# A change to a kernel

A Trainium2 kernel in raw Bass. Each change is traced through the code before it is run; then its result is given, and at the end why.

## The inputs

From the reference program:

~~~python
kernel_name = 'mk_xattn_ffn_d2_seqx_r8_52f7ee'
~~~

The reference program's inputs, by name, type and shape:

~~~text
x: float32 [8, 256, 128]
ctx_1024: float32 [8, 256, 128]
mask_Bx1xSxS2_ik1: int32 [8, 1, 256, 256]
L0_xattn_Wq: float32 [128, 128]
L0_xattn_bq: float32 [128]
L0_xattn_Wk: float32 [128, 128]
L0_xattn_bk: float32 [128]
L0_xattn_Wv: float32 [128, 128]
L0_xattn_bv: float32 [128]
L0_xattn_Wo: float32 [128, 128]
L0_xattn_bo: float32 [128]
L0_ffn_w1: float32 [512, 128]
L0_ffn_conv_w: float32 [512, 1, 3]
L0_ffn_conv_b: float32 [512]
L0_ffn_w2: float32 [128, 512]
L1_xattn_Wq: float32 [128, 128]
L1_xattn_bq: float32 [128]
L1_xattn_Wk: float32 [128, 128]
L1_xattn_bk: float32 [128]
L1_xattn_Wv: float32 [128, 128]
L1_xattn_bv: float32 [128]
L1_xattn_Wo: float32 [128, 128]
L1_xattn_bo: float32 [128]
L1_ffn_router_w: float32 [8, 128]
L1_ffn_fc1_w: float32 [8, 512, 128]
L1_ffn_fc2_w: float32 [8, 128, 512]
~~~

## The kernel

This version passes the check below. Parts that the changes do not touch are left out, as marked.

~~~python
import numpy as np
import concourse.bass as bass
from concourse import mybir
from contextlib import ExitStack
F32 = mybir.dt.float32
F32R = mybir.dt.float32r
BF16 = mybir.dt.bfloat16
I32 = mybir.dt.int32
U32 = mybir.dt.uint32
ALU = mybir.AluOpType
ACT = mybir.ActivationFunctionType
AX = mybir.AxisListType
P = 128
DMA = 16
# ... lines 15 to 50 left out
def build(nc, inp, out):
    NB, S, D = inp["x"].shape
    NT = S // P
    H = 16
    DH = D // H
    SETS, HPS = 4, 4
    HR = P // HPS
    FF = inp["L0_ffn_w1"].shape[0]
    FC = FF // P
    E, EH, _ = inp["L1_ffn_fc1_w"].shape
    EC = EH // P
    GT = 4
    NTT = NB * NT
    NG = NTT // GT
    NTOK = NTT * P
    EARLY_B = NB - 3
    PACK, PACKS = 4, 4
    RING = PACK * PACKS
    EARLY = (EARLY_B * S * 2 // P - (E - 1)) // PACK * PACK
    TILES = NTOK * 2 // P + E - 1
    LATE = TILES - EARLY
    ROW = D + 2
    WR = 3
    SLOTS = ((E - 1) * NTT + TILES + RING - 1) // RING * RING * P
    QSCALE = float(1.0 / np.sqrt(np.float32(DH)))
    assert D == P and DH * H == D and SETS * HPS == H
    with ExitStack() as ctx:
        def sb(name, shape, dt=F32):
            return ctx.enter_context(nc.sbuf_tensor(name, shape, dt))
        def sem(name):
            return ctx.enter_context(nc.semaphore(name))
        ps = ctx.enter_context(nc.psum_tensor("ps", [P, 8, 512], F32))
        BANKS_S = (0, 1)
        BANKS_T = (2, 3, 4)
        BANK_O = (5, 6)
        BANK_M = 7
        BANK_W = (0, 1)
        BANK_X = (2, 3, 4)
# ... lines 89 to 96 left out
        ident = sb("ident", [P, P])
# ... lines 98 to 127 left out
        DA = DH + 1
# ... lines 129 to 149 left out
        r_x = sb("r_x", [P, S])
        bv_wide = r_x[:, :].rearrange("p (l m) -> p l m", l=2)
        rows = sb("rows", [P, 2, 2, NT, ROW])
# ... lines 153 to 156 left out
        r_log = [sb(f"r_log{r}", [P, NT, E]) for r in range(2)]
        r_top = sb("r_top", [P, NT, 8])
        r_idx = sb("r_idx", [P, NT, 8], U32)
        r_gap = sb("r_gap", [P, NT])
        r_pick = sb("r_pick", [P, 2, NT, E])
        r_member = [sb(f"r_member{r}", [P, NT, E], BF16) for r in range(2)]
        r_before = [sb(f"r_before{r}", [P, NT + 1, E], BF16) for r in range(2)]
# ... lines 164 to 170 stand in the diff
        t_limit = sb("t_limit", [1, 2, NTT])
        t_upto = sb("t_upto", [1, E, E])
        t_cmp = sb("t_cmp", [1, E, NTT])
        t_sums = sb("t_sums", [1, E, E])
        t_count = sb("t_count", [1, 2, E])
        t_end = sb("t_end", [1, 2, E])
        t_done = sb("t_done", [1, 3, E])
# ... lines 178 to 180 left out
        t_first = sb("t_first", [1, LATE])
        t_past = sb("t_past", [1, LATE, E - 1])
        t_prod = sb("t_prod", [1, LATE, E - 1])
        t_red = sb("t_red", [1, 2, LATE])
        t_tab = [sb(f"t_tab{w}", [1, 2, LATE], I32) for w in range(2)]
# ... lines 186 to 202 left out
        slots_dram = nc.dram_tensor("slots_dram", (SLOTS, ROW), F32).ap()
# ... lines 204 to 232 left out
        class Att:
            def __init__(self, n):
# ... lines 235 to 240 left out
                self.s_ps, self.s_max = s("s_ps"), s("s_max")
# ... lines 242 to 251 left out
                    return
                self.k_in, self.k_q = s("mask_in"), s("mask_q")
                self.kT_ps, self.kT_sb = s("maskT_ps"), s("maskT_sb")
                self.r_x, self.r_ps, self.r_log = s("router_x"), s("router_ps"), s("router_logits")
                self.r_top = s("router_top")
                self.r_member = s("router_member")
                self.r_gap, self.r_half, self.r_w = s("router_gap"), s("router_tanh"), s("router_weight")
# ... lines 259 to 265 stand in the diff
        h_ps, h_act = sem("h_ps"), sem("h_act")
        g_ps, g_stat, g_round, g_int = sem("g_ps"), sem("g_stat"), sem("g_round"), sem("g_int")
        gi_ps, gi_sb, fy_ps, fx_new = sem("gi_ps"), sem("gi_sb"), sem("fy_ps"), sem("fx_new")
        t_op, t_ready = sem("t_op"), sem("t_ready")
        landed = [sem(f"landed{s}") for s in range(PACKS)]
        y_out = [sem(f"y_out{s}") for s in range(PACKS)]
        m_xT_ps, m_xT_sb = sem("m_xT_ps"), sem("m_xT_sb")
# ... lines 273 to 278 left out
        def after(b, k):
            return not isinstance(b, int) or b > k
        def bodies(eng, body, part, between={}):
            if part == "head":
                body(-2, 0)
                return
            if part == "tail":
                body(NB + 1, 1)
                return
            if part in ("main 1", "rest 1"):
                for b in range(-1 if part == "main 1" else 0, NB):
# ... lines 290 to 300 left out
        def misc_bank(l, b):
            if l == 1 and isinstance(b, int) and b < 0:
                return BANKS_HEAD[b + 2]
            return BANK_M
# ... lines 305 to 311 left out
        def one(t, b):
            return t[:, bass.ds(b, 1)].rearrange("p o f -> p (o f)")
        def x_tiles(b):
            return x_res[:, bass.ds(b * NT, NT), :]
        def x_tile(b, i):
            return x_res[:, bass.ds(b * NT + i, 1), :].rearrange("p o d -> p (o d)")
# ... lines 318 to 324 left out
        def ln_stats(eng, s, b, produced):
# ... lines 326 to 330 left out
            if s is ln_f0 and b > 0:
# ... lines 332 to 340 left out
        def ln_apply(eng, s, b, add_bias=None):
# ... lines 342 to 347 left out
            if add_bias is not None:
# ... lines 349 to 369 left out
        def xn_transposes(eng, s, b, bank, col, ready):
            eng.wait_ge(*ready)
            for i in range(NT):
                last = eng.transpose(ps[:, bank, col + i * P:col + (i + 1) * P], xn[:, i, :], ident[:, :])
# ... lines 374 to 382 left out
        def max_loads(eng, a, b, r, half):
            eng.wait_ge(a.mT_sb, b * 2 + half + 1)
            for part in range(2):
                eng.dma_start(q_stack[r][part:part + (HPS - 1) * HR + 1:HR, 2 * half:2 * half + 2, :].bitcast(F32),
                              maxT[part * HPS:(part + 1) * HPS, half, :, :]).then_inc(a.m_in[half], DMA)
        def context_load(eng, a, b):
            eng.dma_start(ctx_in[:, :, :], inp["ctx_1024"][bass.ds(b, 1)].rearrange("o (i p) d -> p (o i) d", p=P)
                          ).then_inc(a.ctx_in, DMA)
        def mask_load(eng, a, b):
            m_src = inp["mask_Bx1xSxS2_ik1"][bass.ds(b, 1)]
            eng.dma_start(mask_in[:, :, :], m_src.rearrange("o u (i p) k -> p (o u i) k", p=P)).then_inc(a.k_in, DMA)
        def expert_load(eng, e):
            eng.dma_start(fc_raw[e % 4][:, 0, :].rearrange("p (c d) -> p c d", c=EC),
                          inp["L1_ffn_fc1_w"][e].rearrange("(c p) d -> p c d", p=P)).then_inc(fc_loaded[e % 4], DMA)
            eng.dma_start(fc_raw[e % 4][:, 1, :], inp["L1_ffn_fc2_w"][e]).then_inc(fc_loaded[e % 4], DMA)
        def in_packs(s):
            return len([j for j in range(TILES) if j // PACK % PACKS == s])
# ... lines 400 to 410 stand in the diff
            a = att[l]
            def body(b, r):
                if l == 1 and b == -2:
                    eng.wait_ge(att[0].cT_ps, NB)
                    context_load(eng, a, 0)
                    mask_load(eng, a, 0)
# ... lines 417 to 420 left out
                elif exists(b + 2) and after(b, -1 if l == 1 else -2):
# ... lines 422 to 432 left out
                if exists(b + 2):
                    eng.wait_ge(a.qk_lo, b + 3)
                    if after(b, -1):
# ... lines 436 to 456 left out
            bodies(eng, body, part, between)
        @block.sync
        def _(eng):
# ... lines 460 to 486 left out
            eng.dma_start(slots_dram.rearrange("(p t r) w -> p t (r w)", p=P, r=RING),
# ... lines 488 to 494 left out
            attention_sync(eng, 1, "main 1")
            def rows_load(j, first):
                g = j // PACK
                if g >= PACKS and j % PACK == 0:
                    eng.wait_ge(y_out[g % PACKS], g // PACKS * PACK * DMA)
                eng.dma_start(x_ring[:, j % RING, :], slots_dram[bass.ds(first, P), :]).then_inc(landed[g % PACKS], DMA)
# ... lines 501 to 514 stand in the diff
            for g in range(NG):
                eng.dma_start(y_back[:, g, :, :], y_src[:, :, g * GT * D:(g + 1) * GT * D]).then_inc(landed[g], DMA)
            dst = out.rearrange("b (i p) d -> p (b i) d", p=P)
            for g in range(NG):
                eng.wait_ge(y_added, 2 * g + 2)
                eng.dma_start(dst[:, g * GT:(g + 1) * GT, :], x_res[:, g * GT:(g + 1) * GT, :]).then_inc(out_stored, DMA)
            eng.wait_ge(out_stored, NG * DMA)
        def route_members(eng, t, r):
            a = att[1]
            eng.wait_ge(a.r_top, 3 * t + 3)
            eng.tensor_tensor(r_gap[:, :], r_top[:, :, 0], r_top[:, :, 1], ALU.subtract).then_inc(a.r_gap, 1)
            if after(t, 0):
                eng.wait_ge(a.rank_ps, t)
            eng.tensor_tensor(r_member[r][:, :, :], r_pick[:, 0, :, :], r_pick[:, 1, :, :], ALU.add).then_inc(a.r_member, 1)
            eng.tensor_copy(r_before[r][:, 0, :], r_before[1 - r][:, NT, :])
            eng.wait_ge(a.r_member, t * 3 + 1)
            eng.tensor_tensor(r_before[r][:, 1, :], r_before[1 - r][:, NT, :], r_member[r][:, 0, :], ALU.add
                              ).then_inc(a.r_member, 1)
            eng.wait_ge(a.r_member, t * 3 + 2)
            eng.tensor_tensor(r_before[r][:, 2, :], r_before[r][:, 1, :], r_member[r][:, 1, :], ALU.add
                              ).then_inc(a.r_member, 1)
# ... lines 536 to 542 stand in the diff
            eng.tensor_copy(rows[:, r, 1, :, 0:D], rows[:, r, 0, :, 0:D]).then_inc(a.rows, 1)
        def route_weights(eng, t, r):
            a = att[1]
            eng.wait_ge(a.r_half, t + 1)
            for k in range(2):
                last = eng.tensor_scalar(rows[:, r, k, :, D + 1], r_gap[:, :], (0.5, -0.5)[k], 0.5, ALU.mult, ALU.add)
            last.then_inc(a.r_w, 1)
        def route_slots(eng, t, r):
            a = att[1]
            eng.wait_ge(a.rank_sb, t + 1)
            eng.tensor_tensor(r_place[:, :, :], r_rank[:, 0:NT, :], e_base[:, None, :].to_broadcast([P, NT, E]), ALU.add
                              ).then_inc(a.slot, 1)
# ... lines 555 to 568 stand in the diff
                eng.wait_ge(zero_stored, 3 * DMA)
            eng.wait_ge(a.rows, t + 1)
            eng.wait_ge(a.r_w, t + 1)
            eng.wait_ge(a.slot, t * 7 + 7)
# ... lines 573 to 581 stand in the diff
            eng.indirect_dma_start(
                out=y_dram[:, :], out_offset=bass.IndirectOffsetOnAxis(ap=x_ring[:, slot, D:D + 1].bitcast(U32), axis=0),
                in_=x_ring[:, slot, 0:D], in_offset=None, bounds_check=2 * NTOK - 1, oob_is_err=False
            ).then_inc(y_out[j // PACK % PACKS], DMA)
        def moe_gpsimd(eng):
            route_members(eng, NB - 2, 0)
# ... lines 588 to 599 stand in the diff
        def attention_gpsimd(eng, l, part, between={}):
            a = att[l]
            s = (ln_a0, ln_a1)[l]
            def body(b, r):
                if l == 0 and exists(b - 2):
                    quantise_rows(eng, s, b - 2)
                if l == 1 and exists(b + 2):
                    hold(eng, a.k_in, (b + 3) * DMA)
                    if exists(b):
                        hold(eng, a.s_max, (b + 1) * 16)
# ... lines 610 to 614 left out
                if l == 1 and exists(b - 2):
                    route_members(eng, b - 2, r)
                if l == 1 and b == NB - 1:
                    route_weights(eng, b - 2, r)
                    route_slots(eng, b - 2, r)
                    ln_power(eng, s, b - 1)
                    rows_scatter(eng, b - 2, r, (0,))
                    row_copies(eng, b - 1, 1 - r)
                    rows_scatter(eng, b - 2, r, (1,))
# ... lines 624 to 626 left out
                if l == 1 and exists(b - 1):
                    row_copies(eng, b - 1, 1 - r)
                if exists(b + 1):
                    max_parts(b + 1, 1)
                if l == 1 and exists(b - 2):
                    route_weights(eng, b - 2, r)
                    route_slots(eng, b - 2, r)
                    rows_scatter(eng, b - 2, r)
            def max_parts(b, half):
                if after(b, 0):
                    eng.wait_ge(a.mT_ps, b * 2)
                hold(eng, a.s_max, b * 16 + half * 8 + 8)
                src = row_max[:, :, half * 8:half * 8 + 8].rearrange("p i (s j) -> p i s j", j=HPS)
                hi, lo = (max_split[:, :, half, :, part, :] for part in range(2))
# ... lines 641 to 643 left out
            bodies(eng, body, part, between)
        @block.gpsimd
        def _(eng):
            eng.memset(ident[:, :], 0.0).then_inc(const_ready, 1)
            eng.memset(zeros[:, :], 0.0).then_inc(const_ready, 1)
            eng.wait_ge(const_ready, 1)
            eng.affine_select(out=ident[:, :], in_=ident[:, :], compare_op=ALU.not_equal, fill=1.0, base=0,
# ... lines 651 to 704 left out
        def ffn_silu(eng, b, r):
            if after(b, 0):
# ... lines 707 to 711 left out
        def expert_copy(eng, u):
            eng.wait_ge(fc_ps, u + 1)
            eng.activation(experts[:, u * EC * P:(u + 1) * EC * P], ps[:, BANKS_E[u % 3], :], ACT.Copy).then_inc(fc_done, 1)
            if u % 2 == 1 and u // 2 + 4 < E:
                expert_load(eng, u // 2 + 4)
        def context_copy(eng, a, t, bank):
            eng.wait_ge(a.cT_ps, t + 1)
            eng.activation(ctxT[t % 2][:, :], ps[:, bank, 0:S], ACT.Copy).then_inc(a.cT_sb, 1)
        def high_parts(eng, l, bank):
            for w, bias in enumerate((bq[l], bk[l])):
                last = eng.activation(qk_parts[:, 4 * w:4 * w + 2, :],
                                      ps[:, bank, None, w * S:(w + 1) * S].to_broadcast([P, 2, S]),
                                      ACT.Identity, bias=bias[:, 0:1])
            last.then_inc(att[l].qk_hi, 1)
        def max_copy(eng, l, b, half):
            a = att[l]
            eng.wait_ge(a.mT_ps, b * 2 + half + 1)
            if after(b, 0):
# ... lines 730 to 732 left out
            bank = (BANK_M, BANK_O[0])[half]
            eng.activation(maxT[:, half, :, :].rearrange("p s q -> p (s q)"), ps[0:2 * HPS, bank, :],
                           ACT.Copy).then_inc(a.mT_sb, 1)
        def value_copy(eng, l, t):
# ... lines 737 to 742 left out
            eng.activation(v_heads[t % 2][:, :, :, 0:DH],
                           ps[:, BANK_M, 0:NT * D].rearrange("p (i h d) -> p i h d", i=NT, d=DH),
                           ACT.Copy).then_inc(a.v_sb, 1)
        def mask_copy(eng, t):
            a = att[1]
            eng.wait_ge(a.kT_ps, t + 1)
            eng.activation(mask_k[t % 2][:, :, :].rearrange("p k q -> p (k q)"), ps[:, BANK_M, :],
                           ACT.Copy, scale=-1.0 / MASK_A).then_inc(a.kT_sb, 1)
        def ffn_weight_copies(eng, k):
            eng.wait_ge(wT_ps, k + 2)
            bank = (BANK_X + BANK_O)[k]
# ... lines 754 to 757 left out
            eng.activation(dst, ps[:, bank, 0:dst.shape[-1]], ACT.Copy).then_inc(wT_sb, 1)
        def logits_copy(eng, t, r):
            a = att[1]
            eng.wait_ge(a.r_ps, t + 1)
            if after(t, 1):
                eng.wait_ge(a.r_top, 3 * (t - 1))
            eng.activation(r_log[r][:, :, :].rearrange("p i e -> p (i e)"), ps[:, BANK_M, 0:NT * E],
                           ACT.Copy).then_inc(a.r_log, 1)
        def gap_tanh(eng, t):
# ... lines 767 to 778 stand in the diff
            if after(t, 0):
                eng.wait_ge(a.slot, t * 7)
            if t == EARLY_B:
                eng.wait_ge(t_ready, 1)
            eng.activation(r_rank[:, :, :].rearrange("p n e -> p (n e)"), ps[:, BANK_M, S:S + (NT + 1) * E],
                           ACT.Copy).then_inc(a.rank_sb, 1)
        def attention_scalar(eng, l, part, between={}):
            a, at = att[l], AT[l]
            s = (ln_a0, ln_a1)[l]
            def body(b, r):
                for n in range(H):
                    if exists(b):
                        eng.wait_ge(a.t_ps, b * 16 + n + 1)
                        if n % HPS == 0 and (n >= 8 or after(b, 0)):
# ... lines 793 to 795 left out
                    if l == 0 and n == at["a_x"] and exists(b - 2):
                        eng.wait_ge(s.xT, b - 1)
                        eng.activation(one(xnT_all, b - 2), ps[:, BANK_M, 0:S], ACT.Copy).then_inc(s.xs, 1)
                    if l == 1 and n == at["a_log"] and exists(b - 2):
                        logits_copy(eng, b - 2, r)
                    if n == at["a_ctx"] and exists(b + 2):
                        eng.wait_ge(a.cT_ps, b + 3)
                        eng.activation(ctxT[r][:, :], ps[:, misc_bank(l, b), 0:S], ACT.Copy).then_inc(a.cT_sb, 1)
# ... lines 804 to 807 left out
                    if n == at["a_norm"] and exists(b - 1):
                        eng.wait_ge(a.nT_ps, b)
                        eng.activation(o_normT[:, :], ps[:, BANK_O[1], 0:S], ACT.Copy).then_inc(a.nT_sb, 1)
                    if n == at["a_v"] and exists(b + 1):
# ... lines 812 to 816 left out
                        eng.activation(v_heads[1 - r][:, :, :, 0:DH],
                                       ps[:, BANK_M, 0:NT * D].rearrange("p (i h d) -> p i h d", i=NT, d=DH),
                                       ACT.Copy).then_inc(a.v_sb, 1)
                    if n == at["a_qk"] and exists(b + 2):
                        eng.wait_ge(a.qk_ps, b + 3)
                        if after(b, -2):
# ... lines 823 to 834 left out
                        ffn_silu(eng, 0, 0)
                    if l == 1 and n == 12 and exists(b - 2):
                        gap_tanh(eng, b - 2)
                    if n == at["a_out0"] and exists(b):
                        out_copy(b, 0)
                    if n == at["a_max0"] and exists(b + 1):
                        max_copy(eng, l, b + 1, 0)
# ... lines 842 to 848 stand in the diff
                eng.wait_ge(a.pv, b * 4 + 2 * half + 2)
                if after(b, 0):
                    eng.wait_ge(a.oT_ps, b * 2)
                eng.activation(o_raw[:, half, :], ps[:, BANK_O[half], 0:S], ACT.Copy).then_inc(a.o_sb, 1)
            bodies(eng, body, part, between)
        def moe_scalar(eng):
            a = att[1]
            def token_copy(j):
# ... lines 857 to 859 left out
                eng.activation(m_xT[:, j % 2, :], ps[:, BANK_XT, 0:P], ACT.Copy).then_inc(m_xT_sb, 1)
            def silu(j):
# ... lines 862 to 864 left out
                eng.activation(m_h[:, j % 2, :, :].rearrange("p c t -> p (c t)"), ps[:, BANK_W[j % 2], :],
                               ACT.Silu).then_inc(m_act, 1)
            def y_copy(j):
                eng.wait_ge(m_y_ps, j + 1)
                eng.wait_ge(m_xT_ps, j + 1)
                eng.activation(x_ring[:, j % RING, 0:D], ps[:, BANK_Y[j % 2], 0:D], ACT.Copy,
                               scale=x_ring[:, j % RING, D + 1:D + 2]).then_inc(m_y_sb, 1)
            def step(j):
                if j + 2 < TILES:
                    token_copy(j + 2)
                if j + 1 < TILES:
# ... lines 876 to 881 left out
            eng.activation(o_raw[:, 1, :], ps[:, BANK_O[1], 0:S], ACT.Copy).then_inc(a.o_sb, 1)
# ... lines 883 to 886 left out
            eng.activation(o_normT[:, :], ps[:, BANK_O[1], 0:S], ACT.Copy).then_inc(a.nT_sb, 1)
            token_copy(2)
            silu(1)
            y_copy(0)
            gap_tanh(eng, NB - 2)
            token_copy(3)
            silu(2)
# ... lines 894 to 900 stand in the diff
            y_copy(3)
            step(4)
            step(5)
            gap_tanh(eng, NB - 1)
            rank_copy(eng, NB - 1)
            step(6)
            for j in range(7, TILES):
                step(j)
        def ffn_scalar(eng):
            def rounding(b):
                eng.wait_ge(g_stat, b * 5 + 5)
                eng.wait_ge(g_int, b * 2 * NT)
                for i in range(NT):
                    eng.activation(f_round[:, i, :], ps[:, 4 + i, :], ACT.Copy, scale=fa[:, 1, i:i + 1],
                                   bias=ROUND).then_inc(g_round, 1)
            def int_copy(b):
                for i in range(NT):
                    eng.wait_ge(gi_ps, b * NT + NT)
                    eng.wait_ge(fy_ps, b)
                    eng.activation(f_intT[:, i, :, :].rearrange("p c t -> p (c t)"),
                                   ps[:, 6, i * 256:(i + 1) * 256].bitcast(BF16), ACT.Copy).then_inc(gi_sb, 1)
            def xT_copy(b):
                eng.wait_ge(ln_f0.xT, b + 1)
                eng.activation(one(xnT_all, b), ps[:, 6, 0:S], ACT.Copy).then_inc(ln_f0.xs, 1)
# ... lines 925 to 970 left out
        def _(eng):
            eng.wait_ge(wT_ps, 1)
            eng.activation(wq[0][:, :], ps[:, BANK_M, 0:D], ACT.Copy, scale=QSCALE)
            for n, w in enumerate((wk, wv, wo)):
                last = eng.activation(w[0][:, :], ps[:, BANK_M, (n + 1) * D:(n + 2) * D], ACT.Copy)
            last.then_inc(wT_sb, 1)
            eng.wait_ge(bias_loaded, 8 * DMA)
            for l in range(2):
                eng.activation(bq[l][:, :], bq[l][:, :], ACT.Copy, scale=QSCALE).then_inc(bias_ready, 1)
# ... lines 980 to 982 left out
            def pre_copies(half):
                for g in range(half * NB // 4, (half + 1) * NB // 4):
                    eng.wait_ge(ln_pre.xT, g + 1)
                    eng.activation(xnT_all[:, 2 * g:2 * g + 2, :].rearrange("p b t -> p (b t)"), ps[:, g, :],
                                   ACT.Copy).then_inc(ln_pre.xs, 1)
            def second_half():
                pre_copies(1)
                eng.wait_ge(w1_loaded, 4 * DMA)
                eng.activation(wq[1][:, :], w_raw[:, 4, :], ACT.Copy, scale=QSCALE).then_inc(wT_sb, 1)
# ... lines 992 to 1023 left out
        def masked_max(eng, t, n):
# ... lines 1025 to 1033 left out
            last.then_inc(a.s_max, 1)
        def low_parts(eng, l, t, bank):
            a = att[l]
            eng.wait_ge(a.qk_hi, t + 1)
            for w, bias in enumerate((bq[l], bk[l])):
                last = eng.scalar_tensor_tensor(out=qk_parts[:, 2 + w, :], in0=ps[:, bank, w * S:(w + 1) * S],
# ... lines 1040 to 1042 left out
        def attention_vector(eng, l, part, between={}):
            a, at = att[l], AT[l]
            s = (ln_a0, ln_a1)[l]
            def body(b, r):
                for n in range(H):
                    if exists(b + 1):
                        if l == 0:
                            eng.wait_ge(a.s_ps, (b + 1) * 16 + n + 1)
                            eng.tensor_reduce(row_max[:, :, n], ps[:, head_bank(BANKS_S, n)[0], :].rearrange("p (i k) -> p i k", i=NT),
                                              AX.X, ALU.max).then_inc(a.s_max, 1)
# ... lines 1053 to 1065 left out
                    if n == at["d_ln"] and exists(b - 1):
                        if l == 0:
                            ln_apply(eng, s, b - 1)
                        else:
                            ln_rows(eng, b - 1, 1 - r)
                    if l == 0 and n == at["d_quant"] and exists(b - 1):
                        quant_factors(eng, s, b - 1)
            bodies(eng, body, part, between)
# ... lines 1074 to 1080 stand in the diff
            last.then_inc(ln_a1.xn, 1)
        def router_top(eng, t, r):
            a = att[1]
            eng.wait_ge(a.r_log, t + 1)
            if after(t, 0):
                eng.wait_ge(a.slot, t * 7)
            for i in range(NT):
# ... lines 1088 to 1098 left out
        def tile_table(eng, part):
            n = (EARLY, LATE)[part]
            base = part * 16
            eng.wait_ge(att[1].rank_sb, (EARLY_B, NB)[part])
            if part == 0:
                eng.wait_ge(consts, 7)
            counts = r_rank[0:1, NT, :]
            eng.tensor_tensor(t_cmp[:, :, :], counts[:, :, None].to_broadcast([1, E, NTT]),
                              t_limit[:, 1 - part, None, :].to_broadcast([1, E, NTT]), ALU.is_gt).then_inc(t_op, 1)
            eng.wait_ge(t_op, base + 1)
            eng.tensor_reduce(t_count[:, part, :], t_cmp[:, :, :], AX.X, ALU.add).then_inc(t_op, 1)
            eng.wait_ge(t_op, base + 2)
            if part == 1:
# ... lines 1112 to 1114 left out
            eng.tensor_tensor(t_sums[:, :, :], t_count[:, part, None, :].to_broadcast([1, E, E]), t_upto[:, :, :],
                              ALU.mult).then_inc(t_op, 1)
            if part == 0:
# ... lines 1118 to 1122 left out
            eng.tensor_reduce(t_end[:, part, :], t_sums[:, :, :], AX.X, ALU.add).then_inc(t_op, 1)
            eng.wait_ge(t_op, base + 5)
            past, prod = t_past[:, 0:n, :], t_prod[:, 0:n, :]
            eng.tensor_tensor(past, t_end[:, part, None, 0:E - 1].to_broadcast([1, n, E - 1]),
# ... lines 1127 to 1132 left out
            eng.tensor_scalar(t_tab[part][:, 0, 0:n], t_red[:, 0, 0:n], float(EW), None, ALU.mult)
            eng.wait_ge(t_op, base + 9)
            if part == 0:
                last = eng.scalar_tensor_tensor(out=t_tab[0][:, 1, 0:n], in0=t_iota[:, 0:n], scalar=float(P),
                                                in1=t_red[:, 1, 0:n], op0=ALU.mult, op1=ALU.add)
            else:
                last = eng.tensor_tensor(t_tab[1][:, 1, 0:n], t_first[:, 0:n], t_red[:, 1, 0:n], ALU.add)
            last.then_inc(t_ready, 1)
            if part == 1:
                return
            eng.tensor_scalar(t_done[:, 0, :], t_end[:, 0, :], float(EARLY), None, ALU.min).then_inc(t_op, 1)
            eng.tensor_tensor(t_done[:, 1, :], t_end[:, 0, :], t_count[:, 0, :], ALU.subtract).then_inc(t_op, 1)
            eng.wait_ge(t_op, 11)
            eng.tensor_scalar(t_done[:, 1, :], t_done[:, 1, :], float(EARLY), None, ALU.min).then_inc(t_op, 1)
# ... lines 1147 to 1150 left out
            eng.tensor_scalar(t_first[:, :], t_iota[:, 0:LATE], t_done[:, 2, 0:1], float(P), ALU.add, ALU.mult).then_inc(t_op, 1)
# ... lines 1152 to 1155 left out
        def moe_vector(eng):
            a = att[1]
            def weight_copy(j):
                if j >= WR:
                    eng.wait_ge(m_up, j - WR + 1)
                eng.tensor_copy(m_w[:, j % WR, :], experts[:, bass.ds(weight_at[j], EH)]).then_inc(m_weights, 1)
            weight_at = list(table_values(eng, 0, 0))
            for j in range(WR):
                weight_copy(j)
            head_norm(eng, 1, NB - 1)
# ... lines 1166 to 1178 stand in the diff
            weight_at += list(table_values(eng, 1, 0))
            for j in range(10, TILES):
                weight_copy(j)
            for g in range(NG):
                eng.wait_ge(landed[g], (in_packs(g) + 1) * DMA)
                part = x_res[:, g * GT:(g + 1) * GT, :].rearrange("p n d -> p (n d)")
                eng.tensor_tensor(part, part, y_back[:, g, 0, :], ALU.add).then_inc(y_added, 1)
                eng.wait_ge(y_added, 2 * g + 1)
                eng.tensor_tensor(part, part, y_back[:, g, 1, :], ALU.add).then_inc(y_added, 1)
        def ffn_vector(eng):
            def keep_factors(b):
                if after(b, 0):
# ... lines 1191 to 1193 left out
            def quant_scale(b):
# ... lines 1195 to 1199 left out
                if after(b, 0):
# ... lines 1201 to 1203 left out
                if after(b, 0):
# ... lines 1205 to 1251 left out
        def _(eng):
# ... lines 1253 to 1275 left out
            def second_half():
# ... lines 1277 to 1279 left out
                eng.tensor_scalar(neg_mask_eye[:, :], ident[:, :], -MASK_A, None, ALU.mult).then_inc(cast_ready, 1)
                eng.tensor_copy(ident_bf[:, :], ident[:, :])
# ... lines 1282 to 1314 left out
        def expert_transposes(eng, u):
# ... lines 1316 to 1323 left out
            for c in range(EC):
                mm = eng.transpose(ps[:, BANKS_E[u % 3], c * P:(c + 1) * P],
                                   fc_raw[e % 4][:, w, c * P:(c + 1) * P], ident[:, :])
            mm.then_inc(fc_ps, 1)
        def context_transposes(eng, a, bank):
            for i in range(NT):
                mm = eng.transpose(ps[:, bank, i * P:(i + 1) * P], ctx_in[:, i, :], ident[:, :])
            mm.then_inc(a.cT_ps, 1)
        def qk_products(eng, l, t, bank):
            xT = xnT_all[:, bass.ds(t, 1), :].rearrange("p o t -> p (o t)")
            eng.matmul(ps[:, bank, 0:S], wq[l][:, :], xT, start=True, stop=True)
            eng.matmul(ps[:, bank, S:2 * S], wk[l][:, :], ctxT[t % 2][:, :], start=True, stop=True).then_inc(att[l].qk_ps, 1)
        def value_products(eng, l, t):
            for i in range(NT):
                mm = eng.matmul(ps[:, BANK_M, i * D:(i + 1) * D], ctxT[t % 2][:, i * P:(i + 1) * P], wv[l][:, :],
                                start=True, stop=True)
            mm.then_inc(att[l].v_ps, 1)
        def mask_transposes(eng, t):
# ... lines 1342 to 1344 left out
            for k in range(NT):
                for i in range(NT):
                    mm = eng.transpose(ps[:, BANK_M, k * S + i * P:k * S + (i + 1) * P],
                                       mask_q[t % 2][:, i, k * P:(k + 1) * P], ident[:, :])
            mm.then_inc(a.kT_ps, 1)
        def max_transposes(eng, l, b, half):
            a = att[l]
            bank = (BANK_M, BANK_O[0])[half]
            eng.wait_ge(a.m_split, b * 2 + half + 1)
            for st in range(2):
                for i in range(NT):
                    mm = eng.transpose(ps[0:2 * HPS, bank, st * S + i * P:st * S + (i + 1) * P],
                                       max_split[:, i, half, st, :, :].bitcast(F32).rearrange("p m j -> p (m j)"),
                                       ident[:, :])
            mm.then_inc(a.mT_ps, 1)
        def scores(eng, l, b, r, n):
# ... lines 1361 to 1364 left out
            bank, back = head_bank(BANKS_S, n)
            if n >= back or after(b, 0):
                eng.wait_ge(a.s_max, b * 16 + n - back + 1)
            for i in range(NT):
                mm = eng.matmul(ps[:, bank, i * S:(i + 1) * S], q_stack[r][:, st, i * P:(i + 1) * P],
                                k_blocks[r][:, st, j, :], start=True, stop=True)
            mm.then_inc(a.s_ps, 1)
        def ffn_hidden(eng, b, r, half):
            if after(b, 1):
# ... lines 1374 to 1382 left out
        def ffn_weight_transposes(eng, k):
            if k == 0:
                eng.wait_ge(f_tern, 9)
            bank = (BANK_X + BANK_O)[k]
            if k < 4:
                w = w1_taps[:, k, :, :] if k < 3 else ffn_raw[:, 1, :, :]
                for c in range(FC):
                    mm = eng.transpose(ps[:, bank, c * P:(c + 1) * P], w[:, c, :], ident[:, :])
            else:
                mm = eng.transpose(ps[:, bank, 0:E], router_raw[:, :], ident[0:E, 0:E])
            mm.then_inc(wT_ps, 1)
        def weighted_v(eng, l, b, r, st):
            a = att[l]
            eng.wait_ge(a.p_sb, b * 16 + st * HPS + HPS)
            if st == 0:
                eng.wait_ge(a.v_sb, b + 1)
                if after(b, 0):
# ... lines 1400 to 1402 left out
            if st == 2 and after(b, 0):
# ... lines 1404 to 1406 left out
            bank, odd = BANK_O[st // 2], st % 2
            for k in range(NT):
                for j in range(HPS):
                    first = DA + (st * HPS + j) * HR - odd * DA
                    mm = eng.matmul(ps[j * HR:(j + 1) * HR, bank, 0:S], v_aug[r][:, k, first:first + HR],
# ... lines 1412 to 1414 left out
        def attention_tensor(eng, l, part, between={}):
# ... lines 1416 to 1418 left out
            M = BANK_M
# ... lines 1420 to 1434 left out
            def shifted(b, r, n):
# ... lines 1436 to 1442 left out
                bank, back = head_bank(BANKS_T, n)
                if n >= back or after(b, 0):
                    eng.wait_ge(a.p_sb, b * 16 + n - back + 1)
                if l == 1:
                    eng.matmul(ps[:, bank, :], neg_mask_eye[:, :], mask_k[r][:, :, :].rearrange("p i k -> p (i k)"),
                               start=True, stop=False)
                for k in range(NT):
                    mm = eng.matmul(ps[:, bank, k * S:(k + 1) * S], k_blocks[r][:, st, j, k * P:(k + 1) * P],
                                    q_stack[r][:, st, :], start=(l == 0), stop=(l == 0 or k == NT - 1))
                mm.then_inc(a.t_ps, 1)
            def extras(b, r, n):
                if l == 0 and isinstance(b, int) and b == -1 and 8 <= n < 13:
                    ffn_weight_transposes(eng, n - 8)
                if l == 0 and isinstance(b, int) and b == NB and n == 2:
                    eng.wait_ge(a.s_max, NB * 16)
# ... lines 1458 to 1464 left out
                if n == at["ctx"] and exists(b + 2):
# ... lines 1466 to 1472 left out
                    context_transposes(eng, a, M)
                if n == at["max1"] and exists(b):
                    if after(b, 0):
                        eng.wait_ge(a.o_sb, b * 2 - 1)
                    max_transposes(eng, l, b, 1)
                if n == at["qk"] and exists(b + 2):
                    eng.wait_ge(a.cT_sb, b + 3)
                    if l == 0:
                        eng.wait_ge(src_ln.xs, NB // 2 if after(b, -2) else NB // 4)
                    else:
                        eng.wait_ge(src_ln.xs, b + 3)
                    xT = xnT_all[:, bass.ds(b + 2, 1), :].rearrange("p o t -> p (o t)")
                    eng.matmul(ps[:, M, 0:S], wq[l][:, :], xT, start=True, stop=True)
                    eng.matmul(ps[:, M, S:2 * S], wk[l][:, :], ctxT[r][:, :], start=True, stop=True).then_inc(a.qk_ps, 1)
                if n == at["v"] and exists(b + 1):
# ... lines 1488 to 1491 left out
                    for i in range(NT):
                        mm = eng.matmul(ps[:, M, i * D:(i + 1) * D], ctxT[1 - r][:, i * P:(i + 1) * P], wv[l][:, :],
                                        start=True, stop=True)
                    mm.then_inc(a.v_ps, 1)
                if l == 0 and n == at["x"] and exists(b - 2):
# ... lines 1497 to 1500 left out
                    xn_transposes(eng, s, b - 2, M, 0, (s.q, (b - 1) * 6))
# ... lines 1502 to 1505 left out
                        eng.wait_ge(a.kT_sb, b + 2)
                    else:
                        eng.wait_ge(*((s.xs, b - 1) if exists(b - 2) else (a.v_sb, b + 2)))
                    max_transposes(eng, l, b + 1, 0)
                if l == 1 and n == at["x"] and exists(b - 1):
                    if exists(b + 1):
# ... lines 1512 to 1520 stand in the diff
                if exists(b - 1):
                    if n == at["outT"]:
                        if exists(b):
                            eng.wait_ge(a.mT_sb, b * 2 + 2)
                        out_transposes(eng, l, b - 1)
                    if n == at["normT"]:
# ... lines 1527 to 1529 left out
            bodies(eng, body, part, between)
        def router_logits(eng, t):
            a = att[1]
            eng.wait_ge(a.r_x, t + 1)
            if after(t, 0):
                eng.wait_ge(a.rank_sb, t)
            for i in range(NT):
                mm = eng.matmul(ps[:, BANK_M, i * E:(i + 1) * E], r_x[:, i * P:(i + 1) * P], routerT[:, :],
                                start=True, stop=True)
            mm.then_inc(a.r_ps, 1)
        def rank_sums(eng, t, r):
            a = att[1]
            eng.wait_ge(a.r_member, t * 3 + 3)
            n = NT * E
            eng.matmul(ps[:, BANK_M, S:S + n + E], ones[:, :], r_before[r][:, :, :].rearrange("p n e -> p (n e)"),
# ... lines 1545 to 1554 stand in the diff
            eng.wait_ge(a.o_sb, t * 2 + 2)
            for i in range(NT):
                for half in range(SETS // 2):
                    mm = eng.transpose(ps[:, BANK_O[1 - i], half * P:(half + 1) * P], o_raw[:, half, i * P:(i + 1) * P],
                                       ident[:, :])
                mm.then_inc(a.oT_ps, 1)
        def norm_transposes(eng, l, t):
            a = att[l]
            eng.wait_ge(a.o_norm, t * 2 + 2)
            for i in range(NT):
                mm = eng.transpose(ps[:, BANK_O[1], i * P:(i + 1) * P], o_norm[:, i, :], ident[:, :])
# ... lines 1566 to 1573 left out
        def moe_tensor(eng):
            a = att[1]
            def tokens(j):
                if j % PACK == 0:
# ... lines 1578 to 1580 left out
                eng.transpose(ps[:, BANK_XT, 0:P], x_ring[:, j % RING, 0:D], ident[:, :]).then_inc(m_xT_ps, 1)
            def up(j):
# ... lines 1583 to 1586 left out
                for c in range(EC):
                    mm = eng.matmul(ps[:, BANK_W[j % 2], c * P:(c + 1) * P], m_w[:, j % WR, c * P:(c + 1) * P],
                                    m_xT[:, j % 2, :], start=True, stop=True)
                mm.then_inc(m_up, 1)
            def down(j):
# ... lines 1592 to 1594 left out
                for c in range(EC):
                    mm = eng.matmul(ps[:, BANK_Y[j % 2], 0:D], m_h[:, j % 2, c, :],
                                    experts[:, bass.ds(weight_at[j] + (EC + c) * P, D)], start=(c == 0), stop=(c == EC - 1))
                mm.then_inc(m_y_ps, 1)
            def step(j):
                if j + 1 < TILES:
                    up(j + 1)
                if j + 2 < TILES:
# ... lines 1603 to 1607 left out
            weight_at = list(table_values(eng, 0, 0))
# ... lines 1609 to 1616 left out
            tokens(2)
            projection(eng, 1, NB - 1)
            down(0)
            up(2)
            tokens(3)
            eng.wait_ge(a.r_log, NB - 1)
            rank_sums(eng, NB - 2, 0)
# ... lines 1624 to 1630 stand in the diff
            down(3)
            step(4)
            step(5)
            eng.wait_ge(a.r_log, NB)
            rank_sums(eng, NB - 1, 1)
            for j in range(6, EARLY - 2):
                step(j)
            eng.wait_ge(t_ready, 2)
            weight_at += list(table_values(eng, 1, 0))
            step(EARLY - 2)
            for j in range(EARLY - 1, TILES):
                step(j)
        def ffn_tensor(eng):
            def act_transposes(b):
                eng.wait_ge(h_act, b + 1)
                for i in range(NT):
                    eng.wait_ge(g_round, b * NT)
                    for c in range(FC):
                        mm = eng.transpose(ps[:, 4 + i, c * P:(c + 1) * P], f_act[:, c, i * P:(i + 1) * P], ident[:, :])
                    mm.then_inc(g_ps, 1)
            def int_transposes(b):
                if b > 1:
                    eng.wait_ge(ln_f0.xs, b - 1)
                for i in range(NT):
                    eng.wait_ge(g_int, b * 2 * NT + NT + i + 1)
                    eng.wait_ge(gi_sb, b * NT)
                    bank = ps[:, 6, i * 256:(i + 1) * 256].bitcast(BF16)
                    for c in range(FC):
                        mm = eng.transpose(bank[:, c * P:(c + 1) * P], f_int[:, i, c * P:(c + 1) * P], ident_bf[:, :])
# ... lines 1660 to 1758 left out
        def _(eng):
            eng.wait_ge(const_ready, 3)
            eng.wait_ge(w_loaded, 4 * DMA)
            for n in range(4):
                mm = eng.transpose(ps[:, BANK_M, n * D:(n + 1) * D], w_raw[:, n, :], ident[:, :])
            mm.then_inc(wT_ps, 1)
            def pre_transposes(half):
                eng.wait_ge(ln_pre.xn, half + 1)
                for g in range(half * NB // 4, (half + 1) * NB // 4):
                    for i in range(2 * NT):
                        mm = eng.transpose(ps[:, g, i * P:(i + 1) * P], xn_all[:, 2 * g * NT + i, :], ident[:, :])
# ... lines 1770 to 1806 left out
~~~

## The check

Each version is built for the chip and then run in the instruction-level simulator with its race detector on. The run must end, and the outputs must be finite and agree with the reference within bounds. A version can fail by a data race, a semaphore race, a deadlock, NaN or inf, wrong values, a read of memory that it has not written, or a refusal by the build. The simulator fills memory that was never written with NaN and refuses most reads of bytes that still belong to an earlier tile. The race detector takes semaphore waits and drains, with what follows from them, as order. Queue order serves between TensorE's matmuls and transposes, except in the row-tile case below; on another engine it does not order a compute instruction's write after an earlier compute instruction's read, whatever the distance. It also counts as data races, when nothing orders them, two engines on one PSUM bank and 32-partition quadrant, reads included; two matmuls from different row tiles of one tiling mode into one bank and quadrant; and two Pool instructions in which different Q7 cores both read or both write the same 16 partitions, the cores being counted from each operand's start partition. A wait on an engine's compute instruction covers its earlier compute instructions. Most reads of SBUF or PSUM bytes last written under another tensor's name are refused, padding included.

## Change 1, to the kernel above

~~~diff
--- before.py
+++ after.py
@@ -164,7 +164,7 @@
         r_rank = sb("r_rank", [P, NT + 1, E])
         r_place = sb("r_place", [P, NT, E])
         r_chosen = sb("r_chosen", [P, 2, NT, E])
-        r_slot = sb("r_slot", [P, 2, NT], U32)
+        r_slot = [sb(f"r_slot{r}", [P, 2, NT], U32) for r in range(2)]
         NR = E + TILES
         t_num = sb("t_num", [1, NR], I32)
         t_iota = sb("t_iota", [1, NR])
@@ -259,7 +259,7 @@
                 self.rank_ps, self.rank_sb = s("rank_ps"), s("rank_sb")
                 self.slot = s("slot")
                 self.rows = s("rows")
-                self.scattered = s("scattered")
+                self.scattered = [s("scattered0"), s("scattered1")]
         ln_pre, ln_a0, ln_f0, ln_a1 = Ln("pre"), Ln("a0"), Ln("f0"), Ln("a1")
         att = [Att("a0"), Att("a1")]
         fa_kept = sem("fa_kept")
@@ -400,11 +400,13 @@
         def pack_landed(j):
             g = j // PACK
             return landed[g % PACKS], (g // PACKS * PACK + min(PACK, TILES - g * PACK)) * DMA
-        def table_values(eng, part, row):
-            n = (EARLY, LATE)[part]
+        def rows_in_slots(t):
+            return att[1].scattered[t % 2], (t // 2 + 1) * 2 * NT * DMA
+        def table_values(eng, part, row, first=0, end=None):
+            n = (EARLY, LATE)[part] if end is None else end
             top = ((E - 1) * EW, SLOTS - P)[row]
             _, values = nc.values_load_multi_w_load_instructions(
-                t_tab[part][0:1, row, 0:n], engines=[eng.engine], min_val=0, max_val=top,
+                t_tab[part][0:1, row, first:n], engines=[eng.engine], min_val=0, max_val=top,
                 skip_runtime_bounds_check_because="sums of counts that add up to two for each token")
             return values
         def attention_sync(eng, l, part, between={}):
@@ -501,14 +503,19 @@
             a = att[1]
             eng.wait_ge(t_ready, 1)
             firsts = table_values(eng, 0, 1)
-            eng.wait_ge(a.scattered, EARLY_B * 2 * NT * DMA)
+            for t in (EARLY_B - 2, EARLY_B - 1):
+                eng.wait_ge(*rows_in_slots(t))
             for j in range(EARLY):
                 rows_load(j, firsts[j])
             eng.wait_ge(t_ready, 2)
-            firsts = table_values(eng, 1, 1)
-            eng.wait_ge(a.scattered, NB * 2 * NT * DMA)
-            for j in range(EARLY, TILES):
+            firsts = table_values(eng, 1, 1, 0, 2 * PACK)
+            for t in (NB - 2, NB - 1):
+                eng.wait_ge(*rows_in_slots(t))
+            for j in range(EARLY, EARLY + 2 * PACK):
                 rows_load(j, firsts[j - EARLY])
+            firsts = table_values(eng, 1, 1, 2 * PACK)
+            for j in range(EARLY + 2 * PACK, TILES):
+                rows_load(j, firsts[j - EARLY - 2 * PACK])
             for s in range(PACKS):
                 eng.wait_ge(y_out[s], in_packs(s) * DMA)
             y_src = y_dram.rearrange("(k p n) d -> p k (n d)", k=2, p=P)
@@ -536,7 +543,7 @@
         def row_copies(eng, t, r):
             a = att[1]
             if after(t, 1):
-                eng.wait_ge(a.scattered, (t - 1) * 2 * NT * DMA)
+                eng.wait_ge(*rows_in_slots(t - 2))
             for k in range(2):
                 eng.tensor_copy(rows[:, r, k, :, D].bitcast(I32), ids[:, k, bass.ds(t * NT, NT)])
             eng.wait_ge(ln_a1.xn, t + 1)
@@ -555,14 +562,14 @@
             eng.wait_ge(a.slot, t * 7 + 1)
             for k in range(2):
                 eng.tensor_tensor(r_chosen[:, k, :, :], r_pick[:, k, :, :], r_place[:, :, :], ALU.mult).then_inc(a.slot, 1)
-            if after(t, 0):
-                eng.wait_ge(a.scattered, t * 2 * NT * DMA)
             eng.wait_ge(a.slot, t * 7 + 3)
             for n, half in enumerate((E // 2, E // 4, E // 8)):
                 eng.tensor_tensor(r_chosen[:, :, :, 0:half], r_chosen[:, :, :, 0:half], r_chosen[:, :, :, half:2 * half],
                                   ALU.add).then_inc(a.slot, 1)
                 eng.wait_ge(a.slot, t * 7 + 4 + n)
-            eng.tensor_copy(r_slot[:, :, :], r_chosen[:, :, :, 0]).then_inc(a.slot, 1)
+            if after(t, 1):
+                eng.wait_ge(*rows_in_slots(t - 2))
+            eng.tensor_copy(r_slot[r][:, :, :], r_chosen[:, :, :, 0]).then_inc(a.slot, 1)
         def rows_scatter(eng, t, r, choices=(0, 1)):
             a = att[1]
             if not after(t, 0):
@@ -573,9 +580,9 @@
             for k in choices:
                 for i in range(NT):
                     eng.indirect_dma_start(
-                        out=slots_dram[:, :], out_offset=bass.IndirectOffsetOnAxis(ap=r_slot[:, k, i:i + 1], axis=0),
+                        out=slots_dram[:, :], out_offset=bass.IndirectOffsetOnAxis(ap=r_slot[r][:, k, i:i + 1], axis=0),
                         in_=rows[:, r, k, i, :], in_offset=None, bounds_check=SLOTS - 1, oob_is_err=False
-                    ).then_inc(a.scattered, DMA)
+                    ).then_inc(a.scattered[r], DMA)
         def y_scatter(eng, j):
             slot = j % RING
             eng.wait_ge(m_y_sb, j + 1)
@@ -588,12 +595,7 @@
             ln_power(eng, ln_a1, NB - 1)
             route_weights(eng, NB - 2, 0)
             route_slots(eng, NB - 2, 0)
-            rows_scatter(eng, NB - 2, 0, (0,))
-            route_members(eng, NB - 1, 1)
-            rows_scatter(eng, NB - 2, 0, (1,))
-            row_copies(eng, NB - 1, 1)
-            route_weights(eng, NB - 1, 1)
-            route_slots(eng, NB - 1, 1)
+            rows_scatter(eng, NB - 2, 0)
             rows_scatter(eng, NB - 1, 1)
             for j in range(TILES):
                 y_scatter(eng, j)
@@ -767,12 +769,12 @@
             a = att[1]
             eng.wait_ge(a.r_gap, t + 1)
             eng.activation(r_gap[:, :], r_gap[:, :], ACT.Tanh, scale=0.5).then_inc(a.r_half, 1)
-        def router_input(eng, t):
+        def router_input(eng, t, bank):
             a = att[1]
             eng.wait_ge(ln_a1.xT, t + 1)
             if after(t, 0):
                 eng.wait_ge(a.r_ps, t)
-            eng.activation(r_x[:, :], ps[:, BANK_M, 0:S], ACT.Copy).then_inc(a.r_x, 1)
+            eng.activation(r_x[:, :], ps[:, bank, 0:S], ACT.Copy).then_inc(a.r_x, 1)
         def rank_copy(eng, t):
             a = att[1]
             eng.wait_ge(a.rank_ps, t + 1)
@@ -842,7 +844,7 @@
                     if l == 1 and n == at["a_mask"] and exists(b + 1):
                         mask_copy(eng, b + 1)
                     if l == 1 and n == at["a_x"] and exists(b - 1):
-                        router_input(eng, b - 1)
+                        router_input(eng, b - 1, BANK_M if b < NB - 1 else BANK_W[1])
                     if l == 1 and n == (at["a_x"] if b < NB - 1 else 12) and exists(b - 2):
                         rank_copy(eng, b - 2)
             def out_copy(b, half):
@@ -894,7 +896,7 @@
             rank_copy(eng, NB - 2)
             y_copy(1)
             step(2)
-            router_input(eng, NB - 1)
+            router_input(eng, NB - 1, BANK_M)
             token_copy(5)
             silu(4)
             logits_copy(eng, NB - 1, 1)
@@ -1074,7 +1076,7 @@
         def ln_rows(eng, t, r):
             eng.wait_ge(ln_a1.rstd, t * 2 + 2)
             if after(t, 1):
-                eng.wait_ge(att[1].scattered, (t - 1) * 2 * NT * DMA)
+                eng.wait_ge(*rows_in_slots(t - 2))
             for i in range(NT):
                 last = eng.tensor_scalar(rows[:, r, 0, i, 0:D], x_tile(t, i), ln_mv[:, i, 0:1], ln_rstd[:, i:i + 1],
                                          ALU.subtract, ALU.mult)
@@ -1166,13 +1168,18 @@
             router_top(eng, NB - 2, 0)
             weight_copy(3)
             residual_stats(eng, 1, NB - 1)
+            ln_rows(eng, NB - 1, 1)
             weight_copy(4)
+            row_copies(eng, NB - 1, 1)
             weight_copy(5)
-            ln_rows(eng, NB - 1, 1)
             weight_copy(6)
             router_top(eng, NB - 1, 1)
+            eng.wait_ge(a.r_w, NB - 1)
+            route_members(eng, NB - 1, 1)
             weight_copy(7)
             weight_copy(8)
+            route_weights(eng, NB - 1, 1)
+            route_slots(eng, NB - 1, 1)
             tile_table(eng, 1)
             weight_copy(9)
             eng.wait_ge(t_ready, 2)
@@ -1512,9 +1519,10 @@
                         eng.wait_ge(a.mT_sb, b * 2 + 3)
                         if exists(b - 2):
                             rank_sums(eng, b - 2, r)
+                        row_transposes(eng, b - 1, 1 - r, M)
                     else:
-                        eng.wait_ge(a.rank_sb, b - 1)
-                    row_transposes(eng, b - 1, 1 - r)
+                        eng.wait_ge(a.s_max, NB * 16)
+                        row_transposes(eng, b - 1, 1 - r, BANK_W[1])
                 if l == 1 and n == 11 and b == NB - 1:
                     eng.wait_ge(a.r_log, b - 1)
                     rank_sums(eng, b - 2, r)
@@ -1545,10 +1553,10 @@
                        start=True, stop=False)
             eng.matmul(ps[:, BANK_M, S:S + n], tri[:, :], r_member[r][:, :, :].rearrange("p n e -> p (n e)"),
                        start=False, stop=True).then_inc(a.rank_ps, 1)
-        def row_transposes(eng, t, r):
+        def row_transposes(eng, t, r, bank):
             eng.wait_ge(ln_a1.xn, t + 1)
             for i in range(NT):
-                mm = eng.transpose(ps[:, BANK_M, i * P:(i + 1) * P], rows[:, r, 0, i, 0:D], ident[:, :])
+                mm = eng.transpose(ps[:, bank, i * P:(i + 1) * P], rows[:, r, 0, i, 0:D], ident[:, :])
             mm.then_inc(ln_a1.xT, 1)
         def out_transposes(eng, l, t):
             a = att[l]
@@ -1624,7 +1632,7 @@
             down(1)
             step(2)
             eng.wait_ge(a.rank_sb, NB - 1)
-            row_transposes(eng, NB - 1, 1)
+            row_transposes(eng, NB - 1, 1, BANK_M)
             up(4)
             tokens(5)
             router_logits(eng, NB - 1)
~~~

### Trace

1. The diff, hunk by hunk.
- `r_slot` becomes two U32 tensors, chosen by r.
- `scattered` becomes two semaphores.
- `rows_in_slots(t)` is new, and `table_values` gains a range.
- Sync waits for two blocks before each load group, and reads the late table in two parts.
- `row_copies` and `ln_rows` wait for t-2 only.
- `route_slots` drops its wait for t-1 and gains one for t-2.
- `rows_scatter` uses `r_slot[r]` and `scattered[r]`.
- `moe_gpsimd` loses the routing of block NB-1, which goes to `moe_vector`.
- `router_input` and `row_transposes` gain a bank: bank 1 at b == NB-1, with a wait on `s_max` in place of `rank_sb`.

2. Sizes. `landed[g]` is indexed by g < NG with four packs, and r=0 goes with NB-2. That fits NT=2, NB=8, NG=4, and three halvings give E=8. So EARLY_B=5, EARLY=(20-7)//4*4=12, TILES=39, LATE=27. One block scatters 4 DMAs, or 64 counts.

3. Can `t % 2` meet a register? `rows_in_slots` is called only for layer 1, whose "main 1" part runs `for b in range(...)` in Python. The head calls `body(-2, 0)`. All t are integers, and r follows the parity of t (t=6 with 0, t=7 with 1), so `scattered[r]` is `scattered[t % 2]`.

4. Counts. t=0: scattered[0] reaches 64. t=2: 128. t=3: scattered[1] is 128 = (3//2+1)*64. t=7: 256. Can another increment meet the wait for t=3 early? Only t=5 shares that semaphore, and its scatter follows `row_copies(5)` and `route_slots(5)`, both of which wait for t=3. The Trainium skill warns that DMAs sharing a semaphore can fill each other's count; here every wait asks for the full sum of its block and the earlier ones on it, and any later block's scatter on it follows a wait for that sum. Sync asks for 128 and 192 (t=3, 4), then 256 and 256 (t=6, 7), so every block from 0 to 7 is covered.

5. Blocks t-1 and t may now scatter together. Their destination slots are distinct ranks, as for the four unordered scatters of one block. `r_slot[r]` is rewritten only after t-2 landed, and `rows[:, r]` likewise. For t=0 and 1 each `r_slot` is fresh and written before its scatter by `slot` >= 7t+7.

6. Late table. The first call reads entries 0:8, for j=12..19. The second reads 8:27, 19 values, for j=20..38 with index j-20, from 0 to 18. `t_tab[1]` is complete after `t_ready` >= 2 and has no later writer shown. In total 39 values are loaded as before. j=16 waits for `y_out[0]` >= 64, which comes from y_scatter 0..3.

7. `ln_rows(7)` on Vector waits `rstd` >= 16, produced by Pool's `ln_power(7)`. That follows `row_copies(6)` on Pool, so Pool's `rows` increment to 7 precedes Vector's increment to 8. The scatter of t=5 was issued in body 7, before `ln_power(7)`, so its wait of 192 can end. Vector `row_copies(7)` waits `xn` >= 8 before copying. Even if the ids pass through fp32 on Vector, values below 4096 stay exact by the skill's VectorE compute rule.

8. `route_members(7)` on Vector. `r_w` >= 7 covers Pool's `route_members(6)` and `route_weights(6)`: r_before[0] is written, r_gap has been read, and `r_member` stands at 21. Tensor's read of r_before[1] and r_member[1] for t=5 is covered by `rank_ps` >= 7. The adds wait for 22 and 23. Each count is separated by a semaphore, which the skill requires even on one engine.

9. `route_slots(7)` on Vector. Could Pool's `slot` increments mix with Vector's? `router_top(7)` waited `slot` >= 49, so Pool is finished. Vector then takes 50, 51-52, 53, 54, 55, 56, each with its wait. r_place and r_chosen have no Pool reader left. r_slot[1] waits for t=5. The scatter of t=7 waits for rows 8, r_w 8 and slot 56. Pool's scatter of t=6 waits for 7, 7 and 49, already met by Pool's own earlier increments. r_rank[7] is written after slot 49 and read after `rank_sb` >= 8.

10. Does the Vector queue block itself? `weight_copy(j)` needs `m_up` >= j-2. `ln_rows(7)` now stands before weight_copy(4); it needs Pool's `ln_power(7)`, after `residual_stats(7)`, and the landed scatter of t=5. `router_top(7)` needs `r_log` 8, hence silu(4), up(4) and m_weights 5: weight_copy(4) is ahead of it. weight_copy(8) needs up(5).
`route_weights(7)` needs gap_tanh(7), after scalar step(5), whose silu(6) needs up(6) and weight_copy(6), also ahead. rank_sums(7) needs `r_member` 24, given before weight_copy(7). Tensor's up(9) needs weight_copy(9), which follows `tile_table(1)`, whose input `rank_sb` 8 comes earlier. No cycle appears.

11. Pool. `route_members(6)`, `ln_power(7)`, weights and slots of 6, scatter 6, scatter 7, then y scatters. Scatter 7 depends on work up to up(6), with tiles 0..11 landed early. Nothing there needs a y scatter, so no cycle arises.

12. Bank 1 at b=7. `s_max` >= 128 says all score readers of block 7 have finished in body 6, so the transposes meet no reader. Scalar reads `BANK_W[1]`, chosen by the same condition b == 7, after `xT` >= 7. The next writer of bank 1 visible is up(1). It multiplies `m_xT`, filled by token_copy(1), which is on Scalar's queue after `router_input(6)`; its increment covers that read. The wait lines inside `up` are left out, but the operand demands that order.

13. Removed `rank_sb` wait. Did BANK_M lean on it? `row_transposes(6)` no longer touches BANK_M, and `router_logits(6)` waits `rank_sb` >= 6 itself. The r_x overwrite still waits `r_ps` >= 6. Moe's `router_input(7)` and `row_transposes(7)` both name BANK_M, after `rank_sb` >= 7.

14. Build: all moved operations are ordinary SBUF elementwise ones legal on Vector. Growth is one tensor of 16 bytes per partition and one semaphore; the total of semaphores is in part left out.

15. Weighing. No fault remains in the printed lines. The riskiest new accesses are Vector's writes of r_gap and r_before in `route_members(7)`, closed by `eng.wait_ge(a.r_w, NB - 1)`, and the bank 1 reuse, closed by `s_max` >= 128 and token_copy(1). The forecast is that it passes.

Verdict before the run: it passes the check (chance of passing: 82 in 100).

### Result

The version passed the check. It also gave the right result on a Trainium2 chip.

## Why change 1 passed

A near version failed with a semaphore race:

~~~text
SemaphoreRace: Pool (I-1656) increments semaphore 225:a1_scattered from 320 to 336 and is not ordered after SP (I-10840)'s wait for it >= 320, which can be met by Pool (I-1610) (incremented it to 272), Pool (I-1613) (incremented it to 288), Pool (I-1616) (incremented it to 304), Pool (I-1619) (incremented it to 320) and also by Pool (I-1613) (incremented it to 288), Pool (I-1616) (incremented it to 304), Pool (I-1619) (incremented it to 320) and this update: on hardware the wait may pass after either.
~~~

From that version to this one (the hunks that bear on the fault; one other is left out):

~~~diff
--- before.py
+++ after.py
@@ -260,5 +260,5 @@
                 self.slot = s("slot")
                 self.rows = s("rows")
-                self.scattered = s("scattered")
+                self.scattered = [s("scattered0"), s("scattered1")]
         ln_pre, ln_a0, ln_f0, ln_a1 = Ln("pre"), Ln("a0"), Ln("f0"), Ln("a1")
         att = [Att("a0"), Att("a1")]
@@ -401,4 +401,6 @@
             g = j // PACK
             return landed[g % PACKS], (g // PACKS * PACK + min(PACK, TILES - g * PACK)) * DMA
+        def rows_in_slots(t):
+            return att[1].scattered[t % 2], (t // 2 + 1) * 2 * NT * DMA
         def table_values(eng, part, row, first=0, end=None):
             n = (EARLY, LATE)[part] if end is None else end
@@ -502,10 +504,12 @@
             eng.wait_ge(t_ready, 1)
             firsts = table_values(eng, 0, 1)
-            eng.wait_ge(a.scattered, EARLY_B * 2 * NT * DMA)
+            for t in (EARLY_B - 2, EARLY_B - 1):
+                eng.wait_ge(*rows_in_slots(t))
             for j in range(EARLY):
                 rows_load(j, firsts[j])
             eng.wait_ge(t_ready, 2)
             firsts = table_values(eng, 1, 1, 0, 2 * PACK)
-            eng.wait_ge(a.scattered, NB * 2 * NT * DMA)
+            for t in (NB - 2, NB - 1):
+                eng.wait_ge(*rows_in_slots(t))
             for j in range(EARLY, EARLY + 2 * PACK):
                 rows_load(j, firsts[j - EARLY])
@@ -540,5 +544,5 @@
             a = att[1]
             if after(t, 1):
-                eng.wait_ge(a.scattered, (t - 1) * 2 * NT * DMA)
+                eng.wait_ge(*rows_in_slots(t - 2))
             for k in range(2):
                 eng.tensor_copy(rows[:, r, k, :, D].bitcast(I32), ids[:, k, bass.ds(t * NT, NT)])
@@ -565,5 +569,5 @@
                 eng.wait_ge(a.slot, t * 7 + 4 + n)
             if after(t, 1):
-                eng.wait_ge(a.scattered, (t - 1) * 2 * NT * DMA)
+                eng.wait_ge(*rows_in_slots(t - 2))
             eng.tensor_copy(r_slot[r][:, :, :], r_chosen[:, :, :, 0]).then_inc(a.slot, 1)
         def rows_scatter(eng, t, r, choices=(0, 1)):
@@ -579,5 +583,5 @@
                         out=slots_dram[:, :], out_offset=bass.IndirectOffsetOnAxis(ap=r_slot[r][:, k, i:i + 1], axis=0),
                         in_=rows[:, r, k, i, :], in_offset=None, bounds_check=SLOTS - 1, oob_is_err=False
-                    ).then_inc(a.scattered, DMA)
+                    ).then_inc(a.scattered[r], DMA)
         def y_scatter(eng, j):
             slot = j % RING
~~~

The place most easily broken is the count of landed row scatters. Before the change, `route_slots` held `eng.wait_ge(a.scattered, t * 2 * NT * DMA)`, so block 5's scatters were issued only after blocks 0 to 4 had reached 320. The change drops that wait so that two blocks may be in flight.

The near version kept one semaphore and waited only for `(t - 1) * 2 * NT * DMA`, which is 256 at t=5. Sync's wait for 320 could then be met with block 5's first increment standing in for one of block 4's four. The message shows this pair: Pool's 320 to 336 against SP's wait.

Here `.then_inc(a.scattered[r], DMA)` separates adjacent blocks. Sync waits for 128 on the odd semaphore (t=3) and 192 on the even one (t=4). The next increments on them come from t=5 and t=6, whose scatters follow `eng.wait_ge(*rows_in_slots(t - 2))`.

The message decides the near case: a wait must not be reachable by two sets of increments. The Trainium skill's DMA page gives the chip's reason: DMAs in flight on one semaphore can fill each other's counts before the earlier data lands. Harm from the near version on a chip is possible, but not run.

The trace in hindsight. The forecast was right. Step 4 decided it, with step 5: adjacent blocks use different semaphores, and a reuse waits for t-2. One statement in step 4 is false: "Only t=5 shares that semaphore". Blocks 1, 3, 5 and 7 share it. The conclusion survives, since t=1 is already counted in 128 and t=7 waits for t=5. The trace did not say that the dropped wait for t * 64 had protected the single semaphore.

The result settles, for the simulator's schedule, the absence of a cycle in steps 10 and 11. Steps 10 and 12 rested partly on left-out lines of `step`, `up` and `token_copy`.

To carry over. When a change lets one more block of DMAs be in flight, check for every wait, on other engines too, whether a later block's increments can stand in for an earlier one's; semaphores split by parity are sound here only because reuse waits for the block two before.
